# Selective-scan block with residual, then top-2 mixture-of-experts feed-forward

A Trainium2 kernel in raw Bass, and a series of changes to it. Each change is traced through the code, then its result is given.

The first phase walks 4096 tokens in eight chunks of 512: it normalises and projects them, picks two experts per token and scatters the normalised rows into `table_in`. The second phase runs eight `step` trips, each interleaving the state-space scan of chunk `it` with the feed-forward of expert `it` in five blocks of 256 rows. In this phase the sync engine reloads the single buffer `xres` with a chunk of `x`, and gpsimd's `add_x` adds it into `z`, raising `g_x` once per chunk. The last phase gathers two expert rows per token from `table_out`, weights them, adds them to `z` and writes `out`. Semaphores alone order the engines and the DMAs.

## The inputs

The reference program's inputs, by name, type and shape:

~~~text
L0_attn_x: float32 [1, 4096, 256]
L0_attn_W_in: float32 [512, 256]
L0_attn_conv_w: float32 [256, 3]
L0_attn_W_x: float32 [96, 256]
L0_attn_W_dt: float32 [256, 64]
L0_attn_b_dt: float32 [256]
L0_attn_A_log: float32 [256, 16]
L0_attn_D_param: float32 [256]
L0_attn_W_C: float32 [256, 16]
L0_attn_W_out: float32 [256, 256]
L0_ffn_Wg: float32 [8, 256]
L0_ffn_W1: float32 [8, 256, 1024]
L0_ffn_W2: float32 [8, 512, 256]
~~~

## The kernel

This version passes the check below.

~~~python
import concourse.bass as bass
from concourse import mybir
from contextlib import ExitStack
P = 128
T, D, NS, R = 4096, 256, 16, 64
NE, F, CAP = 8, 512, 1280
TC = 512
NCH, TPC, KD = T // TC, TC // P, D // P
QT = 256
NQ, NA = CAP // QT, F // P
NU = KD * NS
EPS = 1e-5
RC = R + NS
CW, CB, CA, CD, CEND = 0, 6, 8, 40, 42
OUT_OF_BOUNDS = 16384
def build(nc, x, w_in, w_out, w_x, w_dtc, wg, par, w1, w2, out):
    f32, f32r, bf16 = mybir.dt.float32, mybir.dt.float32r, mybir.dt.bfloat16
    i32, u32 = mybir.dt.int32, mybir.dt.uint32
    ALU, ACT, AX = mybir.AluOpType, mybir.ActivationFunctionType, mybir.AxisListType.X
    table_in = nc.dram_tensor("expert_in", [NE * CAP, D], f32, kind="Internal").ap()
    table_out = nc.dram_tensor("expert_out", [NE * CAP, D], f32, kind="Internal").ap()
    ctx = ExitStack()
    with ctx:
        def sb(name, shape, dt=f32):
            return ctx.enter_context(nc.sbuf_tensor(name, shape, dt))
        def sem(name):
            return ctx.enter_context(nc.semaphore(name))
        ident = sb("ident", [P, P])
        identb = sb("identb", [P, P], bf16)
        before = sb("before", [P, P], bf16)
        onesb = sb("onesb", [P, P], bf16)
        select = sb("select", [3 * NS, NS, P], bf16)
        desc = sb("desc", [P, TPC, NE])
        w_in_sb = sb("w_in_sb", [P, KD, 2 * D])
        w_out_sb = sb("w_out_sb", [P, KD, D])
        w_x_sb = sb("w_x_sb", [P, KD, R + 2 * NS])
        w_dtc_sb = sb("w_dtc_sb", [RC, D])
        wg_sb = sb("wg_sb", [P, KD, NE])
        par_sb = sb("par_sb", [P, CEND])
        a_neg = sb("a_neg", [P, NU])
        xc = sb("xc", [P, KD, T + 2])
        z = sb("z", [P, T // P, D])
        gate = sb("gate", [P, T // P, 2])
        kept = sb("kept", [P, T // P, 2])
        gap = sb("gap", [P, T // P])
        gidx = sb("gidx", [P, T // P + 2 * TPC, 2], i32)
        region = sb("region", [P, 8192])
        xin = [region[:, h * 1024:(h + 1) * 1024].rearrange("p (j d) -> p j d", d=D) for h in range(2)]
        xn = [region[:, 2048 + h * 1024:3072 + h * 1024].rearrange("p (j d) -> p j d", d=D) for h in range(2)]
        xnT = [region[:, 4096 + h * 1024:5120 + h * 1024].rearrange("p (k t) -> p k t", t=TC) for h in range(2)]
        zeros = region[:, 6144:8192]
        decay = region[:, 0:4096].rearrange("p (u t) -> p u t", t=TC)
        state = region[:, 4096:8192].rearrange("p (g u t) -> p g u t", u=4, t=TC)
        rows = region[:, 0:4096].rearrange("p (h j k d) -> p h j k d", h=2, j=TPC, d=D)
        stats = sb("stats", [P, TPC, 6])
        mv = sb("mv", [P, TPC, 2])
        sd = sb("sd", [P, TPC])
        rstd = sb("rstd", [P, TPC])
        lg = sb("lg", [P, TPC, NE])
        lg2 = sb("lg2", [P, TPC, NE])
        eq = sb("eq", [P, TPC, NE])
        top = sb("top", [P, TPC, 2])
        code = sb("code", [P, TPC, 2])
        hot = sb("hot", [P, TPC, 2, NE])
        hotb = sb("hotb", [P, TPC, NE], bf16)
        base = sb("base", [P, NE])
        pos = sb("pos", [P, TPC, NE])
        hotpos = sb("hotpos", [P, TPC, 2, NE])
        slot = sb("slot", [P, TPC, 2])
        over = sb("over", [P, TPC, 2])
        tmp2 = sb("tmp2", [P, TPC, 2])
        sidx = [sb(f"sidx{h}", [P, TPC * 2], i32) for h in range(2)]
        gst = [sb(f"gst{h}", [P, TPC * 2], i32) for h in range(2)]
        xs = sb("xs", [P, KD, TC])
        proj = sb("proj", [RC, TC])
        dt = sb("dt", [P, KD, TC])
        uu = sb("uu", [P, KD, TC])
        cc = sb("cc", [P, KD, TC])
        dx = sb("dx", [P, KD, TC])
        yy = sb("yy", [P, KD, TC])
        sp = sb("sp", [P, TC])
        rl = sb("rl", [P, TC])
        bsplit = sb("bsplit", [P, TPC, 3 * NS], bf16)
        brest = sb("brest", [P, TPC, NS])
        bT = sb("bT", [3 * NS, TC], bf16)
        drive = sb("drive", [P, 4, TC])
        carry = sb("carry", [P, NU])
        hsum = sb("hsum", [P, TC])
        xres = sb("xres", [P, TPC, D])
        w1_raw = sb("w1_raw", [P, KD, 2 * F])
        w1_hi = sb("w1_hi", [P, KD, 2 * F], f32r)
        w1_lo = sb("w1_lo", [P, KD, 2 * F], f32r)
        w2_sb = sb("w2_sb", [P, NA, D])
        xe = [sb(f"xe{b}", [P, QT // P, D]) for b in range(2)]
        xe_hi = [sb(f"xe_hi{b}", [P, KD, QT], f32r) for b in range(2)]
        xe_lo = [sb(f"xe_lo{b}", [P, KD, QT], f32r) for b in range(2)]
        hh = sb("hh", [P, NA, QT])
        eo = sb("eo", [P, QT // P, D])
        ps = ctx.enter_context(nc.psum_tensor("ps", [P, 8, 512], f32))
        ps_t = ps[:, 0:2, :]
        ps_x = ps[:, 2:4, :]
        ps_z = ps[:, 4:6, :].rearrange("p b (j d) -> p (b j) d", d=D)
        ps_l = ps[:, 6, 0:TPC * NE].rearrange("p (j e) -> p j e", e=NE)
        ps_r = ps[:, 7, 0:TPC * NE].rearrange("p (j e) -> p j e", e=NE)
        ps_c = ps[:, 7, TPC * NE:(TPC + 1) * NE]
        ps_h = ps[:, 0:4, :].rearrange("p a (g t) -> p a g t", t=QT)
        ps_b = ps[:, 4:6, :]
        m0 = ps[:, 6, :]
        m1 = ps[:, 7, :]
        m0b = m0.bitcast(bf16)
        names = """settled v_sum const_ready d_w d_par zero_done x_free0
            var_ready sd_ready xn_ready t_done xnT_ready xc_done xc_kept lg_done hot_ready z_done z_kept
            pos_done idx_ready rows_sent v_self a_self g_self
            pe_t pe_bc pe_s1 pe_s2 pe_dt pe_c pe_xd pe_b pe_bt pe_op
            a_hi a_whi a_dt_read a_abs a_ex a_lg a_c a_proj a_bt a_exp a_gelu a_eo a_xs a_z a_aneg a_gate
            v_lo v_wlo v_dt v_drive v_scan v_conv v_conv_step v_bs v_bs_step v_h v_op v_aneg v_gst v_total v_gate
            g_u g_group g_step g_y g_y_step g_x
            d_raw d_w2 d_xr d_eo""".split()
        S = {n: sem(n) for n in names}
        d_xin = [sem(f"d_xin{h}") for h in range(2)]
        d_scatter = [sem(f"d_scatter{h}") for h in range(2)]
        d_xe = [sem(f"d_xe{b}") for b in range(2)]
        d_gather = [sem(f"d_gather{h}") for h in range(2)]
        d_out = [sem(f"d_out{h}") for h in range(2)]
        def wait(eng, name, value):
            if isinstance(value, int) and value <= 0:
                return
            eng.wait_ge(S[name] if isinstance(name, str) else name, value)
        def settle(eng):
            eng.sem_inc(S["settled"], 1)
        def x_rows(c, n=TPC):
            return x[bass.ds(c * TC, n * P), :].rearrange("(j p) d -> p j d", p=P)
        block = ctx.enter_context(nc.Block())
        @block.sync
        def _(sp_):
            e = sp_
            def load_x(c, h):
                e.dma_start(xin[h], x_rows(c)).then_inc(d_xin[h], 16)
            load_x(0, 0)
            load_x(1, 1)
            e.dma_start(w_in_sb[:, :, :], w_in).then_inc(S["d_w"], 16)
            e.dma_start(wg_sb[:, :, :], wg).then_inc(S["d_w"], 16)
            e.dma_start(par_sb[:, :], par).then_inc(S["d_par"], 16)
            with e.Fori(0, NCH // 2 - 1) as i:
                for h in range(2):
                    e.wait_ge(S["xn_ready"], i * 2 + (h + 1))
                    load_x(i * 2 + (h + 2), h)
            e.dma_start(w_x_sb[:, :, :], w_x).then_inc(S["d_w"], 16)
            e.dma_start(w_out_sb[:, :, :], w_out).then_inc(S["d_w"], 16)
            e.dma_start(w_dtc_sb[:, :], w_dtc).then_inc(S["d_w"], 16)
            def load_w1(i):
                e.dma_start(w1_raw[:, :, :], w1[bass.ds(i * P, P), :].rearrange("p (k f) -> p k f", k=KD)).then_inc(S["d_raw"], 16)
            def load_w2(i):
                e.dma_start(w2_sb[:, :, :], w2[bass.ds(i * P, P), :].rearrange("p (a d) -> p a d", a=NA)).then_inc(S["d_w2"], 16)
            def load_xe(i, q):
                src = table_in[bass.ds(i * CAP + q * QT, QT), :].rearrange("(j p) d -> p j d", p=P)
                e.dma_start(xe[q % 2][:, :, :], src).then_inc(d_xe[q % 2], 16)
            load_w1(0)
            load_w2(0)
            wait(e, "rows_sent", 2 + NCH)
            load_xe(0, 0)
            def step(it, first, last):
                if not last:
                    wait(e, "v_wlo", it * NA + NA)
                    load_w1(it + 1)
                if not first:
                    wait(e, "g_x", it)
                    e.dma_start(xres[:, :, :], x_rows(it - 1)).then_inc(S["d_xr"], 16)
                for q in range(NQ):
                    if q < NQ - 1:
                        wait(e, "pe_t", it * NQ + (q if q else -1))
                        load_xe(it, q + 1)
                    elif not last:
                        wait(e, "pe_t", it * NQ + NQ)
                        load_xe(it + 1, 0)
                    wait(e, "a_eo", it * NQ + (q + 1))
                    dst = table_out[bass.ds(it * CAP + q * QT, QT), :].rearrange("(j p) d -> p j d", p=P)
                    e.dma_start(dst, eo[:, :, :]).then_inc(S["d_eo"], 16)
                if not last:
                    wait(e, "pe_s2", it * NQ + NQ)
                    load_w2(it + 1)
            step(0, True, False)
            with e.Fori(1, NCH - 1) as it:
                step(it, False, False)
            step(NCH - 1, False, True)
            wait(e, "g_x", NCH)
            e.dma_start(xres[:, :, :], x_rows(NCH - 1)).then_inc(S["d_xr"], 16)
            with e.Fori(0, NCH // 2) as i:
                for h in range(2):
                    e.wait_ge(S["v_total"], i * 2 + (h + 3))
                    dst = out[bass.ds((i * 2 + h) * TC, TC), :].rearrange("(j p) d -> p j d", p=P)
                    e.dma_start(dst, z[:, bass.ds((i * 2 + h) * TPC, TPC), :]).then_inc(d_out[h], 16)
            for h in range(2):
                e.wait_ge(d_out[h], 16 * (NCH // 2))
            e.wait_ge(S["d_eo"], 16 * NE * NQ)
        @block.gpsimd
        def _(g):
            cnt = [0]
            def inc(ins):
                cnt[0] += 1
                ins.then_inc(S["const_ready"], 1)
            inc(g.memset(zeros, 0.0))
            inc(g.memset(ident[:, :], 0.0))
            inc(g.memset(before[:, :], 1.0))
            inc(g.memset(onesb[:, :], 1.0))
            inc(g.memset(select[:, :, :], 0.0))
            inc(g.memset(xc[:, :, 0:1], 0.0))
            inc(g.memset(xc[:, :, T + 1:T + 2], 0.0))
            inc(g.memset(carry[:, :], 0.0))
            inc(g.memset(base[:, :], 0.0))
            inc(g.memset(gidx[:, T // P:, :], 0))
            inc(g.iota(desc[:, :, :], pattern=[[0, TPC], [-1, NE]], base=NE, channel_multiplier=0,
                       allow_small_or_imprecise_dtypes=True))
            wait(g, "const_ready", cnt[0])
            inc(g.affine_select(out=ident[:, :], in_=ident[:, :], compare_op=ALU.not_equal, fill=1.0,
                                base=0, pattern=[[-1, P]], channel_multiplier=1))
            inc(g.affine_select(out=before[:, :], in_=before[:, :], compare_op=ALU.is_gt, fill=0.0,
                                base=0, pattern=[[1, P]], channel_multiplier=-1))
            for r in range(3):
                wait(g, "const_ready", cnt[0])
                inc(g.affine_select(out=select[:, :, :], in_=select[:, :, :], compare_op=ALU.not_equal, fill=1.0,
                                    base=-NS * r, pattern=[[-1, NS], [0, P]], channel_multiplier=1))
            wait(g, "const_ready", cnt[0])
            inc(g.tensor_copy(identb[:, :], ident[:, :]))
            assert cnt[0] == N_CONST
            g.sem_inc(S["g_x"], 1)
            g.sem_inc(S["rows_sent"], 2)
            wait(g, "zero_done", 16 * ZERO_DMAS)
            with g.Fori(0, NCH // 2) as i:
                for h in range(2):
                    g.wait_ge(S["idx_ready"], i * 2 + (h + 1))
                    settle(g)
                    for j in range(TPC):
                        for k in range(2):
                            n = 2 * j + k
                            g.indirect_dma_start(table_in, bass.IndirectOffsetOnAxis(ap=sidx[h][:, n:n + 1].bitcast(u32), axis=0),
                                                 xn[h][:, j, :], None, bounds_check=NE * CAP - 1,
                                                 oob_is_err=False).then_inc(d_scatter[h], 16)
                    g.wait_ge(d_scatter[h], i * (32 * TPC) + 32 * TPC)
                    g.sem_inc(S["rows_sent"], 1)
            def drive_job(J, m):
                wait(g, "v_dt", J + 1)
                wait(g, "g_y", J - 1)
                g.tensor_tensor(uu[:, m, :], dt[:, m, :], xs[:, m, :], ALU.mult).then_inc(S["g_u"], 1)
                g.tensor_scalar(dx[:, m, :], xs[:, m, :], par_sb[:, CD + m:CD + m + 1], 0.0, ALU.mult, ALU.add).then_inc(S["g_u"], 1)
            def group(it, G):
                b, m = G % 2, G // 4
                wait(g, "v_scan", it * NU + (4 * G + 4))
                settle(g)
                g.tensor_copy(carry[:, 4 * G:4 * G + 4], state[:, b, :, TC - 1]).then_inc(S["g_step"], 1)
                wait(g, "g_step", it * G_STEPS + group.n + 1)
                g.tensor_tensor(state[:, b, 0:2, :], state[:, b, 0:2, :], state[:, b, 2:4, :], ALU.add).then_inc(S["g_step"], 1)
                wait(g, "g_step", it * G_STEPS + group.n + 2)
                if G % 4 == 0:
                    wait(g, "g_y", it * 2 + m)
                    g.tensor_tensor(hsum[:, :], state[:, b, 0, :], state[:, b, 1, :], ALU.add).then_inc(S["g_group"], 1)
                    group.n += 2
                else:
                    g.tensor_tensor(state[:, b, 0, :], state[:, b, 0, :], state[:, b, 1, :], ALU.add).then_inc(S["g_step"], 1)
                    wait(g, "g_step", it * G_STEPS + group.n + 3)
                    wait(g, "g_group", it * 8 + G)
                    g.tensor_tensor(hsum[:, :], hsum[:, :], state[:, b, 0, :], ALU.add).then_inc(S["g_group"], 1)
                    group.n += 3
            def y_job(it, m):
                J = it * 2 + m
                wait(g, "g_group", it * 8 + 4 * (m + 1))
                wait(g, "a_c", J + 1)
                wait(g, "pe_op", it * 2)
                g.tensor_tensor(hsum[:, :], hsum[:, :], cc[:, m, :], ALU.mult).then_inc(S["g_y_step"], 1)
                wait(g, "g_y_step", J + 1)
                g.tensor_tensor(yy[:, m, :], hsum[:, :], dx[:, m, :], ALU.add).then_inc(S["g_y"], 1)
            def add_x(c):
                wait(g, "v_op", c * 2 + 2)
                wait(g, "d_xr", (c + 1) * 16)
                zc = z[:, bass.ds(c * TPC, TPC), :]
                g.tensor_tensor(zc, zc, xres[:, :, :], ALU.add).then_inc(S["g_x"], 1)
            drive_job(0, 0)
            def step(it, first, last):
                group.n = 0
                drive_job(it * 2 + 1, 1)
                for G in range(8):
                    group(it, G)
                    if G == 3:
                        y_job(it, 0)
                    if G == 4 and not first:
                        add_x(it - 1)
                    if G == 5 and not last:
                        drive_job(it * 2 + 2, 0)
                y_job(it, 1)
                assert group.n == G_STEPS
            step(0, True, False)
            with g.Fori(1, NCH - 1) as it:
                step(it, False, False)
            step(NCH - 1, False, True)
            add_x(NCH - 1)
            g.wait_ge(S["d_eo"], 16 * NE * NQ)
            with g.Fori(0, NCH // 2) as i:
                for h in range(2):
                    g.wait_ge(S["v_gst"], i * 2 + (h + 1))
                    g.wait_ge(S["v_total"], i * 2 + (h + 1))
                    settle(g)
                    for j in range(TPC):
                        for k in range(2):
                            n = 2 * j + k
                            g.indirect_dma_start(rows[:, h, j, k, :], None, table_out,
                                                 bass.IndirectOffsetOnAxis(ap=gst[h][:, n:n + 1].bitcast(u32), axis=0)).then_inc(d_gather[h], 16)
        @block.scalar
        def _(a):
            a.sem_inc(S["xc_kept"], 1)
            wait(a, "const_ready", 1)
            per = 2048
            tin = table_in.rearrange("(p r) d -> p (r d)", p=P)
            for n in range(ZERO_DMAS):
                a.dma_start(tin[:, n * per:(n + 1) * per], zeros).then_inc(S["zero_done"], 16)
            wait(a, "d_par", 16)
            a.activation(a_neg[:, :], par_sb[:, CA:CA + NU], ACT.Exp).then_inc(S["a_aneg"], 1)
            with a.Fori(0, NCH // 2) as i:
                for h in range(2):
                    c = i * 2 + h
                    a.wait_ge(S["var_ready"], c + 1)
                    a.activation(sd[:, :], mv[:, :, 1], ACT.Sqrt).then_inc(S["sd_ready"], 1)
                    a.wait_ge(S["t_done"], c + 1)
                    a.wait_ge(S["z_done"], c + 1)
                    a.activation(xnT[h], ps_t, ACT.Copy).then_inc(S["xnT_ready"], 1)
                    a.wait_ge(S["xc_done"], c + 1)
                    a.activation(xc[:, :, bass.ds(c * TC + 1, TC)], ps_x, ACT.Copy).then_inc(S["xc_kept"], 1)
            def split_w(i, q4, part):
                if q4 is not None:
                    wait(a, "pe_s1", q4 + part + 1)
                if part == 0:
                    wait(a, "d_raw", i * 16 + 16)
                dst = w1_hi[:, :, :].rearrange("p k (g f) -> p k g f", g=2)[:, :, :, part * P:(part + 1) * P]
                src = w1_raw[:, :, :].rearrange("p k (g f) -> p k g f", g=2)[:, :, :, part * P:(part + 1) * P]
                for k in range(KD):
                    a.activation(dst[:, k], src[:, k], ACT.Copy).then_inc(S["a_whi"], 1)
            def dt_job(J, m):
                b = par_sb[:, CB + m:CB + m + 1]
                wait(a, "pe_dt", J + 1)
                wait(a, "v_dt", J)
                a.activation(sp[:, :], m0, ACT.Abs, bias=b).then_inc(S["a_abs"], 1)
                a.activation(rl[:, :], m0, ACT.Relu, bias=b).then_inc(S["a_dt_read"], 1)
                wait(a, "a_abs", J + 1)
                a.activation(sp[:, :], sp[:, :], ACT.Exp, scale=-1.0).then_inc(S["a_ex"], 1)
                wait(a, "a_ex", J + 1)
                a.activation(sp[:, :], sp[:, :], ACT.Ln, bias=1.0).then_inc(S["a_lg"], 1)
            def c_job(J, m):
                wait(a, "pe_c", J + 1)
                wait(a, "g_y", J - 1)
                a.activation(cc[:, m, :], m0, ACT.Copy).then_inc(S["a_c"], 1)
            def silu_xs(c):
                wait(a, "v_conv", c * 2 + 2)
                a.activation(xs[:, :, :], xs[:, :, :], ACT.Silu).then_inc(S["a_xs"], 1)
            def proj_out(c):
                wait(a, "pe_xd", c + 1)
                a.activation(proj[:, :], m0[0:RC, :], ACT.Copy).then_inc(S["a_proj"], 1)
            def bt_out(c):
                wait(a, "pe_bt", c + 1)
                a.activation(bT[:, :], m0b[0:3 * NS, 0:TC], ACT.Copy).then_inc(S["a_bt"], 1)
            a.wait_ge(S["idx_ready"], NCH)
            a.activation(gap[:, :], gap[:, :], ACT.Exp).then_inc(S["a_gate"], 1)
            silu_xs(0)
            for part in range(NA):
                split_w(0, None, part)
            proj_out(0)
            dt_job(0, 0)
            c_job(0, 0)
            bt_out(0)
            wait(a, "rows_sent", 2 + NCH)
            wait(a, "z_done", 2 + NCH)
            def high(it, q):
                wait(a, "pe_t", it * NQ + (q + 1))
                prev = 4 * (q - 1) if q >= 2 else (0 if q == 0 else -4)
                wait(a, "pe_s1", it * (NQ * NA) + prev)
                a.activation(xe_hi[q % 2][:, :, :], m0.rearrange("p (k t) -> p k t", t=QT), ACT.Copy).then_inc(S["a_hi"], 1)
            def exps(it, n):
                for _ in range(n):
                    u = exps.u
                    exps.u += 1
                    if u % NS == 0:
                        wait(a, "v_dt", it * 2 + (u // NS + 1))
                    wait(a, "v_scan", it * NU + (u - 7))
                    a.activation(decay[:, u % 8, :], dt[:, u // NS, :], ACT.Exp, scale=a_neg[:, u:u + 1]).then_inc(S["a_exp"], 1)
            def eo_out(it, q):
                wait(a, "pe_s2", it * NQ + (q + 1))
                wait(a, "d_eo", (it * NQ + q) * 16)
                a.activation(eo[:, :, :], m1.rearrange("p (j d) -> p j d", d=D), ACT.Copy).then_inc(S["a_eo"], 1)
            def step(it, last):
                exps.u = 0
                high(it, 0)
                exps(it, 2)
                dt_job(it * 2 + 1, 1)
                c_job(it * 2 + 1, 1)
                for q in range(NQ):
                    exps(it, 2)
                    if q:
                        eo_out(it, q - 1)
                    exps(it, 2 if q else 1)
                    if q == 1:
                        zc = z[:, bass.ds(it * TPC, TPC), :]
                        if not last:
                            silu_xs(it + 1)
                        a.activation(zc, zc, ACT.Silu).then_inc(S["a_z"], 1)
                    wait(a, "pe_s1", it * (NQ * NA) + NA * (q + 1))
                    wait(a, "pe_s2", it * NQ + q)
                    a.activation(hh[:, :, :], ps_h[:, :, 0, :], ACT.Gelu).then_inc(S["a_gelu"], 1)
                    if q < NQ - 1:
                        high(it, q + 1)
                    if not last:
                        if q == 2:
                            proj_out(it + 1)
                        if q == 3:
                            dt_job(it * 2 + 2, 0)
                            c_job(it * 2 + 2, 0)
                        if q == 4:
                            for part in range(NA):
                                split_w(it + 1, it * (NQ * NA) + 4 * NA, part)
                    exps(it, min(NU - exps.u, 3 if q < 2 else 2))
                assert exps.u == NU
                eo_out(it, NQ - 1)
                if not last:
                    bt_out(it + 1)
            step(0, False)
            with a.Fori(1, NCH - 1) as it:
                step(it, False)
            step(NCH - 1, True)
        @block.vector
        def _(v):
            def norm(c, h, n):
                v.wait_ge(d_xin[h], n * 16 + 16)
                for j in range(TPC):
                    v.bn_stats(stats[:, j, :], xin[h][:, j, :]).then_inc(S["v_self"], 1)
                v.wait_ge(S["v_self"], c * V0 + TPC)
                settle(v)
                for j in range(TPC):
                    v.bn_aggr(mv[:, j, :], stats[:, j, :]).then_inc(S["v_self"], 1)
                v.wait_ge(S["v_self"], c * V0 + 2 * TPC)
                v.tensor_scalar(mv[:, :, 1], mv[:, :, 1], EPS, None, ALU.add).then_inc(S["var_ready"], 1)
                v.wait_ge(S["sd_ready"], c + 1)
                v.reciprocal(rstd[:, :], sd[:, :]).then_inc(S["v_self"], 1)
                v.wait_ge(S["v_self"], c * V0 + 2 * TPC + 1)
                v.wait_ge(S["rows_sent"], c + 1)
                for j in range(TPC):
                    last = v.tensor_scalar(xn[h][:, j, :], xin[h][:, j, :], mv[:, j, 0:1], rstd[:, j:j + 1],
                                           ALU.subtract, ALU.mult)
                last.then_inc(S["xn_ready"], 1)
            def route(c, h):
                n = [0]
                def link(ins):
                    n[0] += 1
                    ins.then_inc(S["g_self"], 1)
                    v.wait_ge(S["g_self"], c * VR + n[0])
                def bc(ap):
                    return ap.unsqueeze(2).to_broadcast([P, TPC, NE])
                v.wait_ge(S["lg_done"], c + 1)
                link(v.tensor_copy(lg[:, :, :], ps_l))
                for k, src in enumerate((lg, lg2)):
                    link(v.tensor_reduce(top[:, :, k], src[:, :, :], AX, ALU.max))
                    link(v.tensor_tensor(eq[:, :, :], src[:, :, :], bc(top[:, :, k]), ALU.is_equal))
                    link(v.tensor_tensor(eq[:, :, :], eq[:, :, :], desc[:, :, :], ALU.mult))
                    link(v.tensor_reduce(code[:, :, k], eq[:, :, :], AX, ALU.max))
                    link(v.tensor_tensor(hot[:, :, k, :], desc[:, :, :], bc(code[:, :, k]), ALU.is_equal))
                    if k == 0:
                        link(v.scalar_tensor_tensor(lg2[:, :, :], hot[:, :, 0, :], -3.0e38, lg[:, :, :], ALU.mult, ALU.add))
                v.tensor_tensor(hotb[:, :, :], hot[:, :, 0, :], hot[:, :, 1, :], ALU.add).then_inc(S["hot_ready"], 1)
                v.tensor_tensor(gap[:, bass.ds(c * TPC, TPC)], top[:, :, 1], top[:, :, 0], ALU.subtract)
                v.wait_ge(S["z_done"], c + 3)
                v.tensor_copy(z[:, bass.ds(c * TPC, TPC), :], ps_z).then_inc(S["z_kept"], 1)
                v.wait_ge(S["pos_done"], c + 1)
                link(v.tensor_tensor(pos[:, :, :], ps_r, base[:, :].unsqueeze(1).to_broadcast([P, TPC, NE]), ALU.add))
                link(v.tensor_tensor(base[:, :], base[:, :], ps_c, ALU.add))
                link(v.tensor_tensor(hotpos[:, :, :, :], hot[:, :, :, :], pos[:, :, :].unsqueeze(2).to_broadcast([P, TPC, 2, NE]), ALU.mult))
                link(v.tensor_reduce(slot[:, :, :], hotpos[:, :, :, :], AX, ALU.add))
                link(v.tensor_scalar(over[:, :, :], slot[:, :, :], float(CAP), float(OUT_OF_BOUNDS), ALU.is_ge, ALU.mult))
                link(v.scalar_tensor_tensor(tmp2[:, :, :], slot[:, :, :], float(NE * CAP), over[:, :, :], ALU.add, ALU.add))
                link(v.scalar_tensor_tensor(sidx[h][:, :].rearrange("p (j k) -> p j k", k=2), code[:, :, :], -float(CAP), tmp2[:, :, :], ALU.mult, ALU.add))
                link(v.tensor_scalar(tmp2[:, :, :], slot[:, :, :], float(CAP - 1), float(NE * CAP), ALU.min, ALU.add))
                link(v.tensor_scalar(kept[:, bass.ds(c * TPC, TPC), :], over[:, :, :], 0.0, None, ALU.is_equal))
                v.scalar_tensor_tensor(gidx[:, bass.ds(c * TPC, TPC), :], code[:, :, :], -float(CAP), tmp2[:, :, :], ALU.mult, ALU.add).then_inc(S["idx_ready"], 1)
                assert n[0] == VR
            v.sem_inc(S["z_kept"], 1)
            v.sem_inc(S["hot_ready"], 1)
            wait(v, "const_ready", N_CONST)
            norm(0, 0, 0)
            with v.Fori(0, NCH // 2 - 1) as i:
                norm(i * 2 + 1, 1, i)
                route(i * 2, 0)
                norm(i * 2 + 2, 0, i + 1)
                route(i * 2 + 1, 1)
            norm(NCH - 1, 1, NCH // 2 - 1)
            route(NCH - 2, 0)
            route(NCH - 1, 1)
            def conv(c):
                wait(v, "g_u", c * 4)
                wait(v, "xc_kept", 1 + NCH)
                n = c * 4
                for tap in range(3):
                    for m in range(KD):
                        src = xc[:, m, bass.ds(c * TC + tap, TC)]
                        w = par_sb[:, CW + 3 * m + tap:CW + 3 * m + tap + 1]
                        if tap == 0:
                            v.tensor_scalar(xs[:, m, :], src, w, None, ALU.mult).then_inc(S["v_conv_step"], 1)
                        else:
                            v.wait_ge(S["v_conv_step"], n + (2 * (tap - 1) + m + 1))
                            v.scalar_tensor_tensor(xs[:, m, :], src, w, xs[:, m, :], ALU.mult, ALU.add)\
                             .then_inc(S["v_conv_step" if tap == 1 else "v_conv"], 1)
            def b_split(c):
                src = m0[:, 0:TPC * NS].rearrange("p (j n) -> p j n", n=NS)
                hi, mid, lo = (bsplit[:, :, r * NS:(r + 1) * NS] for r in range(3))
                wait(v, "pe_b", c + 1)
                v.tensor_copy(hi, src).then_inc(S["v_bs_step"], 1)
                v.wait_ge(S["v_bs_step"], c * 3 + 1)
                v.tensor_tensor(brest[:, :, :], src, hi, ALU.subtract).then_inc(S["v_bs_step"], 1)
                v.wait_ge(S["v_bs_step"], c * 3 + 2)
                v.tensor_copy(mid, brest[:, :, :]).then_inc(S["v_bs_step"], 1)
                v.wait_ge(S["v_bs_step"], c * 3 + 3)
                v.tensor_tensor(lo, brest[:, :, :], mid, ALU.subtract).then_inc(S["v_bs"], 1)
            def dt_out(J, m):
                wait(v, "a_lg", J + 1)
                v.scalar_tensor_tensor(dt[:, m, :], rl[:, :], 1e-5, sp[:, :], ALU.add, ALU.add).then_inc(S["v_dt"], 1)
            def split_w(i, part):
                wait(v, "a_whi", i * (2 * NA) + 2 * (part + 1))
                for k in range(KD):
                    dst, raw, hi = (t[:, :, :].rearrange("p k (g f) -> p k g f", g=2)[:, k, :, part * P:(part + 1) * P]
                                    for t in (w1_lo, w1_raw, w1_hi))
                    last = v.tensor_tensor(dst, raw, hi, ALU.subtract)
                last.then_inc(S["v_wlo"], 1)
            conv(0)
            wait(v, "a_aneg", 1)
            v.tensor_scalar(a_neg[:, :], a_neg[:, :], -1.0, None, ALU.mult).then_inc(S["v_aneg"], 1)
            wait(v, "a_gate", 1)
            v.tensor_scalar(gate[:, :, 0], gap[:, :], 1.0, None, ALU.add).then_inc(S["v_gate"], 1)
            wait(v, "v_gate", 1)
            v.reciprocal(gate[:, :, 0], gate[:, :, 0]).then_inc(S["v_gate"], 1)
            wait(v, "v_gate", 2)
            v.tensor_tensor(gate[:, :, 1], gate[:, :, 0], gap[:, :], ALU.mult).then_inc(S["v_gate"], 1)
            wait(v, "v_gate", 3)
            v.tensor_tensor(gate[:, :, :], gate[:, :, :], kept[:, :, :], ALU.mult).then_inc(S["v_gate"], 1)
            b_split(0)
            for part in range(NA):
                split_w(0, part)
            dt_out(0, 0)
            wait(v, "rows_sent", 2 + NCH)
            wait(v, "z_done", 2 + NCH)
            def low(it, q):
                wait(v, "a_hi", it * NQ + (q + 1))
                v.tensor_tensor(xe_lo[q % 2][:, :, :], m0.rearrange("p (k t) -> p k t", t=QT), xe_hi[q % 2][:, :, :],
                                ALU.subtract).then_inc(S["v_lo"], 1)
            def drive_unit(it, u):
                if u % NS == 0:
                    wait(v, "g_u", (it * 2 + (u // NS + 1)) * 2)
                wait(v, "pe_bc", it * NU + (u + 1))
                v.tensor_tensor(drive[:, u % 4, :], ps_b[:, u % 2, :], uu[:, u // NS, :], ALU.mult).then_inc(S["v_drive"], 1)
            def units(it, n):
                for _ in range(n):
                    u = units.u
                    units.u += 1
                    if u + 1 < NU:
                        drive_unit(it, u + 1)
                    if u % 4 == 0:
                        wait(v, "g_group", it * 8 + (u // 4 - 1))
                    wait(v, "a_exp", it * NU + (u + 1))
                    wait(v, "v_drive", it * NU + (u + 1))
                    v.tensor_tensor_scan(state[:, (u // 4) % 2, u % 4, :], decay[:, u % 8, :], drive[:, u % 4, :],
                                         carry[:, u:u + 1], ALU.mult, ALU.add).then_inc(S["v_scan"], 1)
            def project_out(c, half):
                wait(v, "pe_op", c * 2 + (half + 1))
                wait(v, "a_z", c + 1)
                zc = z[:, bass.ds(c * TPC + 2 * half, 2), :]
                v.tensor_tensor(zc, zc, m1.rearrange("p (j d) -> p j d", d=D), ALU.mult).then_inc(S["v_op"], 1)
            def step(it, first, last):
                units.u = 0
                low(it, 0)
                drive_unit(it, 0)
                units(it, 1)
                dt_out(it * 2 + 1, 1)
                for q in range(NQ):
                    units(it, 4 if q else 3)
                    wait(v, "a_gelu", it * NQ + (q + 1))
                    v.tensor_tensor(hh[:, :, :], hh[:, :, :], ps_h[:, :, 1, :], ALU.mult).then_inc(S["v_h"], 1)
                    if q < NQ - 1:
                        low(it, q + 1)
                    if q == 0 and not last:
                        conv(it + 1)
                    if q in (1, 2) and not first:
                        project_out(it - 1, q - 1)
                    if q == 2 and not last:
                        b_split(it + 1)
                    if q == 3 and not last:
                        dt_out(it * 2 + 2, 0)
                    if q == 4 and not last:
                        for part in range(NA):
                            split_w(it + 1, part)
                    units(it, min(NU - units.u, 3 if q < 2 else 2))
                units(it, NU - units.u)
            step(0, True, False)
            with v.Fori(1, NCH - 1) as it:
                step(it, False, False)
            step(NCH - 1, False, True)
            for half in range(2):
                project_out(NCH - 1, half)
            def next_indices(c, h):
                dst = gst[h][:, :].rearrange("p (j k) -> p j k", k=2)
                v.tensor_copy(dst, gidx[:, bass.ds(c * TPC, TPC), :]).then_inc(S["v_gst"], 1)
            v.sem_inc(S["v_total"], 2)
            for h in range(2):
                next_indices(h, h)
            v.wait_ge(S["g_x"], NCH + 1)
            with v.Fori(0, NCH // 2) as i:
                for h in range(2):
                    c = i * 2 + h
                    v.wait_ge(d_gather[h], i * (32 * TPC) + 32 * TPC)
                    next_indices(c + 2, h)
                    for k in range(2):
                        for j in range(TPC):
                            g = gate[:, bass.ds(c * TPC + j, 1), k]
                            zj = z[:, bass.ds(c * TPC + j, 1), :].rearrange("p j d -> p (j d)")
                            if k == 0:
                                v.scalar_tensor_tensor(rows[:, h, j, 0, :], rows[:, h, j, 0, :], g, zj, ALU.mult, ALU.add).then_inc(S["v_sum"], 1)
                            else:
                                v.wait_ge(S["v_sum"], c * TPC + (j + 1))
                                last = v.scalar_tensor_tensor(zj, rows[:, h, j, 1, :], g, rows[:, h, j, 0, :], ALU.mult, ALU.add)
                    last.then_inc(S["v_total"], 1)
        @block.tensor
        def _(pe):
            mm = nc.tensor.matmul
            pe.sem_inc(S["z_done"], 2)
            wait(pe, "const_ready", N_CONST)
            wait(pe, "d_w", 32)
            with pe.Fori(0, NCH // 2) as i:
                for h in range(2):
                    c = i * 2 + h
                    pe.wait_ge(S["xn_ready"], c + 1)
                    for k in range(KD):
                        for j in range(TPC):
                            last = nc.tensor.transpose(ps_t[:, k, j * P:(j + 1) * P], xn[h][:, j, k * P:(k + 1) * P], ident[:, :])
                    last.then_inc(S["t_done"], 1)
                    pe.wait_ge(S["xnT_ready"], c + 1)
                    pe.wait_ge(S["xc_kept"], c + 1)
                    for m in range(KD):
                        for k in range(KD):
                            last = mm(ps_x[:, m, :], w_in_sb[:, k, m * P:(m + 1) * P], xnT[h][:, k, :], start=k == 0, stop=k == KD - 1)
                    last.then_inc(S["xc_done"], 1)
                    pe.wait_ge(S["hot_ready"], c + 1)
                    for j in range(TPC):
                        for k in range(KD):
                            last = mm(ps_l[:, j, :], xnT[h][:, k, j * P:(j + 1) * P], wg_sb[:, k, :], start=k == 0, stop=k == KD - 1)
                    last.then_inc(S["lg_done"], 1)
                    pe.wait_ge(S["z_kept"], c + 1)
                    for j in range(TPC):
                        for k in range(KD):
                            last = mm(ps_z[:, j, :], xnT[h][:, k, j * P:(j + 1) * P], w_in_sb[:, k, D:2 * D], start=k == 0, stop=k == KD - 1)
                    last.then_inc(S["z_done"], 1)
                    pe.wait_ge(S["hot_ready"], c + 2)
                    for j in range(TPC):
                        mm(ps_r[:, j, :], before[:, :], hotb[:, j, :], start=True, stop=j == 0)
                        for b in range(j):
                            mm(ps_r[:, j, :], onesb[:, :], hotb[:, b, :], start=False, stop=b == j - 1)
                    for j in range(TPC):
                        last = mm(ps_c, onesb[:, :], hotb[:, j, :], start=j == 0, stop=j == TPC - 1)
                    last.then_inc(S["pos_done"], 1)
            def dtc(J, m, prev):
                wait(pe, *prev)
                mm(m0, w_dtc_sb[0:R, m * P:(m + 1) * P], proj[0:R, :], start=True, stop=True).then_inc(S["pe_dt"], 1)
                wait(pe, "a_dt_read", J + 1)
                mm(m0, w_dtc_sb[R:RC, m * P:(m + 1) * P], proj[R:RC, :], start=True, stop=True).then_inc(S["pe_c"], 1)
            def x_dbl(c, prev):
                wait(pe, *prev)
                wait(pe, "a_xs", c + 1)
                for k in range(KD):
                    last = mm(m0[0:RC, :], w_x_sb[:, k, 0:RC], xs[:, k, :], start=k == 0, stop=k == KD - 1)
                last.then_inc(S["pe_xd"], 1)
                wait(pe, "a_proj", c + 1)
                for j in range(TPC):
                    for k in range(KD):
                        last = mm(m0[:, j * NS:(j + 1) * NS], xs[:, k, j * P:(j + 1) * P], w_x_sb[:, k, RC:RC + NS], start=k == 0, stop=k == KD - 1)
                last.then_inc(S["pe_b"], 1)
            def b_transpose(c, prev):
                wait(pe, *prev)
                wait(pe, "v_bs", c + 1)
                settle(pe)
                for j in range(TPC):
                    last = nc.tensor.transpose(m0b[0:3 * NS, j * P:(j + 1) * P], bsplit[:, j, :], identb[:, :])
                last.then_inc(S["pe_bt"], 1)
            wait(pe, "d_w", 80)
            x_dbl(0, ("hot_ready", 1 + NCH))
            dtc(0, 0, ("v_bs", 1))
            b_transpose(0, ("a_c", 1))
            wait(pe, "xc_kept", 1 + NCH)
            wait(pe, "z_kept", 1 + NCH)
            wait(pe, "idx_ready", NCH)
            def transposes(it, q, prev):
                wait(pe, *prev)
                per = 3 if q % 2 == 0 else 2
                wait(pe, d_xe[q % 2], (it * per + (q // 2 + 1)) * 16)
                for k in range(KD):
                    for j in range(QT // P):
                        last = nc.tensor.transpose(m0[:, k * QT + j * P:k * QT + (j + 1) * P], xe[q % 2][:, j, k * P:(k + 1) * P], ident[:, :])
                last.then_inc(S["pe_t"], 1)
            def broadcast(it, n=1):
                for _ in range(n):
                    u = broadcast.u
                    if u == NU:
                        return
                    broadcast.u += 1
                    if u == 0:
                        wait(pe, "a_bt", it + 1)
                    wait(pe, "v_drive", it * NU + (u - 1))
                    mm(ps_b[:, u % 2, :], select[:, u % NS, :], bT[:, :], start=True, stop=True).then_inc(S["pe_bc"], 1)
            def first_product(it, q, a):
                b = q % 2
                if a == 0:
                    wait(pe, "v_h", it * NQ + q)
                    wait(pe, "v_lo", it * NQ + (q + 1))
                if q == 0:
                    wait(pe, "v_wlo", it * NA + (a + 1))
                for part in range(2):
                    c0 = part * F + a * P
                    n = 0
                    for k in range(KD):
                        for w, xx in ((w1_hi, xe_hi), (w1_hi, xe_lo), (w1_lo, xe_hi)):
                            last = mm(ps_h[:, a, part, :], w[:, k, c0:c0 + P], xx[b][:, k, :], start=n == 0, stop=n == 3 * KD - 1)
                            n += 1
                last.then_inc(S["pe_s1"], 1)
            def second_product(it, q, j):
                if j == 0:
                    wait(pe, "v_h", it * NQ + (q + 1))
                    if q == 0:
                        wait(pe, "d_w2", it * 16 + 16)
                for a in range(NA):
                    last = mm(m1[:, j * D:(j + 1) * D], hh[:, a, j * P:(j + 1) * P], w2_sb[:, a, :], start=a == 0, stop=a == NA - 1)
                if j == QT // P - 1:
                    last.then_inc(S["pe_s2"], 1)
            def out_product(c, half):
                wait(pe, "g_y", c * 2 + 2)
                for j in range(2):
                    t0 = (2 * half + j) * P
                    for m in range(KD):
                        last = mm(m1[:, j * D:(j + 1) * D], yy[:, m, t0:t0 + P], w_out_sb[:, m, :], start=m == 0, stop=m == KD - 1)
                last.then_inc(S["pe_op"], 1)
            def step(it, first, last):
                broadcast.u = 0
                broadcast(it, 2)
                transposes(it, 0, ("a_bt", it + 1))
                dtc(it * 2 + 1, 1, ("v_lo", it * NQ + 1))
                for q in range(NQ):
                    for a in range(NA):
                        first_product(it, q, a)
                        broadcast(it)
                    if q == 0:
                        transposes(it, 1, ("a_c", it * 2 + 2))
                    elif q == NQ - 1:
                        pass
                    elif q == 3 and not last:
                        transposes(it, q + 1, ("v_bs", it + 2))
                    else:
                        transposes(it, q + 1, ("v_lo", it * NQ + (q + 1)))
                    broadcast(it)
                    if q in (1, 2) and not first:
                        wait(pe, "a_eo", it * NQ + q)
                        out_product(it - 1, q - 1)
                    if q == 2 and not last:
                        x_dbl(it + 1, ("v_lo", it * NQ + 4))
                    if q == 3 and not last:
                        dtc(it * 2 + 2, 0, ("v_lo", it * NQ + 5))
                    if q in (1, 2) and not first:
                        wait(pe, "v_op", (it - 1) * 2 + q)
                    else:
                        wait(pe, "a_eo", it * NQ + q)
                    for j in range(QT // P):
                        second_product(it, q, j)
                        if not (q >= 2 and j == 1):
                            broadcast(it)
                assert broadcast.u == NU
                if not last:
                    b_transpose(it + 1, ("a_c", it * 2 + 3))
            step(0, True, False)
            with pe.Fori(1, NCH - 1) as it:
                step(it, False, False)
            step(NCH - 1, False, True)
            wait(pe, "a_eo", NCH * NQ)
            out_product(NCH - 1, 0)
            wait(pe, "v_op", 2 * NCH - 1)
            out_product(NCH - 1, 1)
N_CONST = 17
ZERO_DMAS = NE * CAP * D // P // 2048
V0 = 2 * TPC + 1
VR = 21
G_STEPS = 22
def kernel(**inputs):
    import numpy as np
    import concourse.bacc as bacc
    from concourse.bass_utils import run_bass_kernel_spmd
    def cols(w):
        w = np.asarray(w)
        return np.ascontiguousarray(w.reshape(KD, P, -1).transpose(1, 0, 2))
    i = {k: np.asarray(v) for k, v in inputs.items()}
    w_x = i["L0_attn_W_x"]
    w_x = np.concatenate([w_x[:R], w_x[R + NS:], w_x[R:R + NS]], axis=0)
    par = np.concatenate([cols(i["L0_attn_conv_w"]).reshape(P, -1), cols(i["L0_attn_b_dt"]).reshape(P, -1),
                          cols(i["L0_attn_A_log"]).reshape(P, -1), cols(i["L0_attn_D_param"]).reshape(P, -1)], axis=1)
    arrays = {
        "x": np.ascontiguousarray(i["L0_attn_x"].reshape(T, D)),
        "w_in": cols(i["L0_attn_W_in"].T),
        "w_out": cols(i["L0_attn_W_out"].T),
        "w_x": cols(w_x.T),
        "w_dtc": np.ascontiguousarray(np.concatenate([i["L0_attn_W_dt"].T, i["L0_attn_W_C"].T], axis=0)),
        "wg": cols(i["L0_ffn_Wg"].T),
        "par": np.ascontiguousarray(par),
        "w1": np.ascontiguousarray(i["L0_ffn_W1"].reshape(NE, KD, P, 2 * F).transpose(0, 2, 1, 3).reshape(NE * P, -1)),
        "w2": np.ascontiguousarray(i["L0_ffn_W2"].reshape(NE, NA, P, D).transpose(0, 2, 1, 3).reshape(NE * P, -1)),
    }
    nc = bacc.Bacc("TRN2", target_bir_lowering=False, num_devices=1)
    f32 = mybir.dt.float32
    aps = [nc.dram_tensor(n, a.shape, f32, kind="ExternalInput").ap() for n, a in arrays.items()]
    out = nc.dram_tensor("out", [T, D], f32, kind="ExternalOutput").ap()
    build(nc, *aps, out)
    r = run_bass_kernel_spmd(nc, [arrays], core_ids=[0])
    return r.results[0]["out"].reshape(1, T, D)
~~~

## The check

Each version is built for the chip and then run in the instruction-level simulator with its race detector on. The run must end, and the outputs must be finite and agree with the reference within bounds. A version can fail by a data race (a PSUM bank conflict among them), a semaphore race, a deadlock, NaN or inf, wrong values, a read of memory that it has not written, or a refusal by the build. The simulator fills memory that was never written with NaN and refuses most reads of bytes that still belong to an earlier tile.

## Change 1, to the kernel above

~~~diff
--- before.py
+++ after.py
@@ -164,7 +164,7 @@
                     wait(e, "v_wlo", it * NA + NA)
                     load_w1(it + 1)
                 if not first:
-                    wait(e, "g_x", it)
+                    wait(e, "g_x", it - 1)
                     e.dma_start(xres[:, :, :], x_rows(it - 1)).then_inc(S["d_xr"], 16)
                 for q in range(NQ):
                     if q < NQ - 1:
@@ -183,7 +183,7 @@
             with e.Fori(1, NCH - 1) as it:
                 step(it, False, False)
             step(NCH - 1, False, True)
-            wait(e, "g_x", NCH)
+            wait(e, "g_x", NCH - 1)
             e.dma_start(xres[:, :, :], x_rows(NCH - 1)).then_inc(S["d_xr"], 16)
             with e.Fori(0, NCH // 2) as i:
                 for h in range(2):
~~~

The change lowers by one the `g_x` count that the sync engine awaits before each reload of `xres`, in `step` and after the last step. Two things are to be checked: whether `add_x(it - 2)` has finished reading `xres` before `step` loads `x_rows(it - 1)`, and whether `add_x(NCH - 2)` has finished reading `xres` before `x_rows(NCH - 1)` is loaded.

gpsimd raises `g_x` once at the start and once per `add_x`, so `wait(e, "g_x", it - 1)` covers the calls only up to `add_x(it - 3)`. Another chain reaches `add_x(it - 2)`, which stands in gpsimd `step(it - 1)` between groups 4 and 5. The Trainium skill's page "GPSIMD Engine Reference" states that each core starts an instruction after its share of the previous one, and that completion needs all eight cores. That step's sixth `g_group` increment therefore follows `add_x(it - 2)`.

The vector engine waits for six groups, `it * 8 + (u // 4 - 1)` at unit 28. Units 26 to 29 precede the fifth `v_h` of the step. `second_product` awaits that `v_h`, `eo_out` awaits `pe_s2`, and sync awaits `a_eo` at 5 * `it` inside `step(it - 1)`, before the reload. At `it` = 1 nothing has read `xres` yet.

For the last load, `add_x(6)` precedes `g_group` 62, then `v_h`, `pe_s2` and `a_eo` each reach 40. Sync waits for `a_eo` 40 in `step(NCH - 1)`, ahead of loading `x_rows(NCH - 1)`.

Verdict: it passes the check.

Result: the version passed the check.

## Change 2, on top of change 1

~~~diff
--- before.py
+++ after.py
@@ -43,7 +43,7 @@
         gate = sb("gate", [P, T // P, 2])
         kept = sb("kept", [P, T // P, 2])
         gap = sb("gap", [P, T // P])
-        gidx = sb("gidx", [P, T // P + 2 * TPC, 2], i32)
+        gidx = sb("gidx", [P, T // P, 2], i32)
         region = sb("region", [P, 8192])
         xin = [region[:, h * 1024:(h + 1) * 1024].rearrange("p (j d) -> p j d", d=D) for h in range(2)]
         xn = [region[:, 2048 + h * 1024:3072 + h * 1024].rearrange("p (j d) -> p j d", d=D) for h in range(2)]
@@ -52,6 +52,7 @@
         decay = region[:, 0:4096].rearrange("p (u t) -> p u t", t=TC)
         state = region[:, 4096:8192].rearrange("p (g u t) -> p g u t", u=4, t=TC)
         rows = region[:, 0:4096].rearrange("p (h j k d) -> p h j k d", h=2, j=TPC, d=D)
+        total = region[:, 4096:6144].rearrange("p (h j d) -> p h j d", h=2, d=D)
         stats = sb("stats", [P, TPC, 6])
         mv = sb("mv", [P, TPC, 2])
         sd = sb("sd", [P, TPC])
@@ -108,7 +109,7 @@
         m0 = ps[:, 6, :]
         m1 = ps[:, 7, :]
         m0b = m0.bitcast(bf16)
-        names = """settled v_sum const_ready d_w d_par zero_done x_free0
+        names = """settled const_ready d_w d_par zero_done x_free0
             var_ready sd_ready xn_ready t_done xnT_ready xc_done xc_kept lg_done hot_ready z_done z_kept
             pos_done idx_ready rows_sent v_self a_self g_self
             pe_t pe_bc pe_s1 pe_s2 pe_dt pe_c pe_xd pe_b pe_bt pe_op
@@ -187,9 +188,9 @@
             e.dma_start(xres[:, :, :], x_rows(NCH - 1)).then_inc(S["d_xr"], 16)
             with e.Fori(0, NCH // 2) as i:
                 for h in range(2):
-                    e.wait_ge(S["v_total"], i * 2 + (h + 3))
+                    e.wait_ge(S["v_total"], i * 2 + (h + 1))
                     dst = out[bass.ds((i * 2 + h) * TC, TC), :].rearrange("(j p) d -> p j d", p=P)
-                    e.dma_start(dst, z[:, bass.ds((i * 2 + h) * TPC, TPC), :]).then_inc(d_out[h], 16)
+                    e.dma_start(dst, total[:, h]).then_inc(d_out[h], 16)
             for h in range(2):
                 e.wait_ge(d_out[h], 16 * (NCH // 2))
             e.wait_ge(S["d_eo"], 16 * NE * NQ)
@@ -208,7 +209,6 @@
             inc(g.memset(xc[:, :, T + 1:T + 2], 0.0))
             inc(g.memset(carry[:, :], 0.0))
             inc(g.memset(base[:, :], 0.0))
-            inc(g.memset(gidx[:, T // P:, :], 0))
             inc(g.iota(desc[:, :, :], pattern=[[0, TPC], [-1, NE]], base=NE, channel_multiplier=0,
                        allow_small_or_imprecise_dtypes=True))
             wait(g, "const_ready", cnt[0])
@@ -223,7 +223,6 @@
             wait(g, "const_ready", cnt[0])
             inc(g.tensor_copy(identb[:, :], ident[:, :]))
             assert cnt[0] == N_CONST
-            g.sem_inc(S["g_x"], 1)
             g.sem_inc(S["rows_sent"], 2)
             wait(g, "zero_done", 16 * ZERO_DMAS)
             with g.Fori(0, NCH // 2) as i:
@@ -297,7 +296,6 @@
             with g.Fori(0, NCH // 2) as i:
                 for h in range(2):
                     g.wait_ge(S["v_gst"], i * 2 + (h + 1))
-                    g.wait_ge(S["v_total"], i * 2 + (h + 1))
                     settle(g)
                     for j in range(TPC):
                         for k in range(2):
@@ -598,27 +596,27 @@
             step(NCH - 1, False, True)
             for half in range(2):
                 project_out(NCH - 1, half)
-            def next_indices(c, h):
-                dst = gst[h][:, :].rearrange("p (j k) -> p j k", k=2)
-                v.tensor_copy(dst, gidx[:, bass.ds(c * TPC, TPC), :]).then_inc(S["v_gst"], 1)
-            v.sem_inc(S["v_total"], 2)
-            for h in range(2):
-                next_indices(h, h)
-            v.wait_ge(S["g_x"], NCH + 1)
+            v.wait_ge(S["g_x"], NCH)
             with v.Fori(0, NCH // 2) as i:
                 for h in range(2):
+                    if h == 0:
+                        for hh_ in range(2):
+                            c = i * 2 + hh_
+                            v.tensor_copy(gst[hh_][:, :].rearrange("p (j k) -> p j k", k=2), gidx[:, bass.ds(c * TPC, TPC), :]).then_inc(S["v_gst"], 1)
                     c = i * 2 + h
                     v.wait_ge(d_gather[h], i * (32 * TPC) + 32 * TPC)
-                    next_indices(c + 2, h)
-                    for k in range(2):
-                        for j in range(TPC):
-                            g = gate[:, bass.ds(c * TPC + j, 1), k]
-                            zj = z[:, bass.ds(c * TPC + j, 1), :].rearrange("p j d -> p (j d)")
-                            if k == 0:
-                                v.scalar_tensor_tensor(rows[:, h, j, 0, :], rows[:, h, j, 0, :], g, zj, ALU.mult, ALU.add).then_inc(S["v_sum"], 1)
-                            else:
-                                v.wait_ge(S["v_sum"], c * TPC + (j + 1))
-                                last = v.scalar_tensor_tensor(zj, rows[:, h, j, 1, :], g, rows[:, h, j, 0, :], ALU.mult, ALU.add)
+                    v.wait_ge(S["v_self"], i * (2 * TPC) + (NCH * V0 + h * TPC))
+                    for j in range(TPC):
+                        gt = gate[:, bass.ds(c * TPC + j, 1), :].rearrange("p j k -> p (j k)")
+                        v.scalar_tensor_tensor(rows[:, h, j, 0, :], rows[:, h, j, 0, :], gt[:, 0:1], z[:, c * TPC + j, :],
+                                               ALU.mult, ALU.add).then_inc(S["v_self"], 1)
+                    if h == 0:
+                        v.wait_ge(S["g_step"], 1)
+                    for j in range(TPC):
+                        gt = gate[:, bass.ds(c * TPC + j, 1), :].rearrange("p j k -> p (j k)")
+                        v.wait_ge(S["v_self"], i * (2 * TPC) + (NCH * V0 + h * TPC + j + 1))
+                        last = v.scalar_tensor_tensor(total[:, h, j, :], rows[:, h, j, 1, :], gt[:, 1:2], rows[:, h, j, 0, :],
+                                                      ALU.mult, ALU.add)
                     last.then_inc(S["v_total"], 1)
         @block.tensor
         def _(pe):
@@ -781,7 +779,7 @@
             out_product(NCH - 1, 0)
             wait(pe, "v_op", 2 * NCH - 1)
             out_product(NCH - 1, 1)
-N_CONST = 17
+N_CONST = 16
 ZERO_DMAS = NE * CAP * D // P // 2048
 V0 = 2 * TPC + 1
 VR = 21
~~~

The final combine now writes a two-half `total` buffer inside `region` instead of `z`, copies both `gst` halves together, and drops the `gidx` padding and the initial `g_x` increment. Two things are to be checked: whether each gather into `rows[:, h]` starts only after the vector engine's last use of that half, and whether each output DMA has read `total[:, h]` before that half is rewritten.

In trip `i` the gathers into `rows[:, h]` wait for `v_gst` at `i * 2 + (h + 1)`. The vector engine makes both of that trip's `v_gst` increments at `h == 0`, behind every combine of trip `i - 1` in its queue. The Trainium skill's page "PSUM — Partial Sum Buffer" calls that queue strict FIFO. In trip 1 the counts 3 and 4 thus follow the last uses of both halves in trip 0, so the first place holds.

The output DMA of trip 0 reads `total[:, 0]` after `v_total` 1 and raises `d_out[0]` to 16 when it is done. The only waits on `d_out` are sync's own, after its loop. In trip 1 the vector engine, at `h == 0`, waits for `d_gather[0]` at 256, `v_self` from 80 up and `g_step` at 1. In their loop those gathers wait only for `v_gst` 3, `v_self` counts vector work, and `g_step` stopped at 176 in the scan phase. None of them follows the DMA's read. The write of `total[:, 0, 0, :]` for chunk 2 can land while chunk 0 is still being read out.

Verdict: it fails with a data race.

Result: the version failed with a data race.

~~~text
RaceCondition: Single-core race (core 0)
WRITE(region) without proper synchronization with prior op READ(region) that updates d_out0 to 16, but this WRITE only waited on d_out0 >= 0. The prior op is SDMA packets on HWDGE queue of SP (qSPDynamicHW) engines 0,1,2,3,4,5,6,7,8,9,10,11,12,13,14,15 (#118 on engine 0).
Prior Instruction I-263 :  SP DMACopy out=[dt.float32@out_set:R[SP_tmp_261][[256, 128], [32768, 4], [1, 256]], R64[SP_bcreg1_lo:SP_bcreg1_hi]] in=[dt.float32@region_set+4096:[[8192, 128], [256, 4], [1, 256]], R64[SP_bcreg1_lo:SP_bcreg1_hi]] queue=qSPDynamicHW mode=Copy oob_is_err=True cce_op=AluOpType.bypass single_packet=False ant_dge_precooked=True  update:S[d_out0]+=16
[cut]
~~~

## Change 3, on top of change 1

~~~diff
--- before.py
+++ after.py
@@ -223,7 +223,6 @@
             wait(g, "const_ready", cnt[0])
             inc(g.tensor_copy(identb[:, :], ident[:, :]))
             assert cnt[0] == N_CONST
-            g.sem_inc(S["g_x"], 1)
             g.sem_inc(S["rows_sent"], 2)
             wait(g, "zero_done", 16 * ZERO_DMAS)
             with g.Fori(0, NCH // 2) as i:
@@ -604,7 +603,7 @@
             v.sem_inc(S["v_total"], 2)
             for h in range(2):
                 next_indices(h, h)
-            v.wait_ge(S["g_x"], NCH + 1)
+            v.wait_ge(S["g_x"], NCH)
             with v.Fori(0, NCH // 2) as i:
                 for h in range(2):
                     c = i * 2 + h
~~~

The change removes the initial `g_x` increment on the gpsimd engine and lowers the vector engine's wait before the final combine from `NCH + 1` to `NCH`. Two things are to be checked: whether the sync engine's `g_x` waits can be met and order each `xres` reload after the preceding `add_x`, and whether the vector wait on `NCH` covers `add_x(NCH - 1)`.

`g_x` now counts completed `add_x` calls alone. Sync waits for `it - 1`: 0 at `it` = 1, then 1 to 6, and 7 after the last step. A count of `it - 1` means `add_x(0)` to `add_x(it - 2)` are done, so each reload follows the preceding reader. `add_x(it - 2)` runs in gpsimd `step(it - 1)` and needs `d_xr` at 16 * (`it` - 1), supplied by loads through sync's `step(it - 1)`. Its other wait, `v_op`, is raised by `project_out(it - 2, 1)` in that same vector step at `q` = 2. It needs nothing that sync issues behind the `g_x` wait, so the wait can be met. Likewise `add_x(6)` brings 7 using the seventh load, from `step(7)`.

`v.wait_ge(S["g_x"], NCH)` needs 8, which only the eighth call, `add_x(NCH - 1)`, supplies. That call waits for `v_op` 16, raised by `project_out(NCH - 1, half)` ahead of the vector wait, and for `d_xr` 128, the load behind sync's count of 7. No circle forms, and its write of `z` is complete before the combine reads it.

Verdict: it passes the check.

Result: the version passed the check.

## Change 4, on top of change 1

~~~diff
--- before.py
+++ after.py
@@ -164,7 +164,7 @@
                     wait(e, "v_wlo", it * NA + NA)
                     load_w1(it + 1)
                 if not first:
-                    wait(e, "g_x", it - 1)
+                    wait(e, "g_x", it)
                     e.dma_start(xres[:, :, :], x_rows(it - 1)).then_inc(S["d_xr"], 16)
                 for q in range(NQ):
                     if q < NQ - 1:
~~~

The change raises the sync engine's `g_x` wait inside `step` from `it - 1` to `it` and leaves the wait after the last step at `NCH - 1`. Two things are to be checked: whether `add_x(NCH - 2)` has finished reading `xres` before `x_rows(NCH - 1)` is loaded, and whether `g_x` can reach `it` before the load that `add_x(it - 1)` awaits.

After the last step `wait(e, "g_x", NCH - 1)` asks for 7, which the initial increment and `add_x(0)` to `add_x(5)` supply. `add_x(6)` is covered elsewhere. It stands between groups 4 and 5 of gpsimd `step(7)`, and each core finishes its share of it before starting on group 5. At unit 28 the vector engine waits for `g_group` 7 * 8 + 6 = 62, which includes group 5. The `v_h` increment to 40 is issued behind that wait, `second_product` awaits it, `eo_out` awaits `pe_s2` 40, and sync awaits `a_eo` 40 before its last store of `eo`. The load of `x_rows(NCH - 1)` comes after that store.

Inside `step`, a count of `it` is the initial increment plus `add_x(0)` to `add_x(it - 2)`. `add_x(it - 2)` needs `d_xr` at 16 * (`it` - 1), reached by the load in sync's `step(it - 1)`; the load now held back serves `add_x(it - 1)`. Sync has also passed `a_eo` 5 * `it`, which by the same chain follows `add_x(it - 2)`. At `it` = 1 the initial increment suffices.

Verdict: it passes the check.

Result: the version passed the check.
